# A change to a kernel

A Trainium2 kernel in raw Bass. Each change is traced through the code before it is run; then its result is given, and at the end why.

## The inputs

From the reference program:

~~~python
kernel_name = 'mk_gnn_resnorm_d4_gnn_r64_5759e9'
~~~

The reference program's inputs, by name, type and shape:

~~~text
x: float32 [100000, 32]
src: int32 [25000]
dst: int32 [25000]
edge_attr3_2x32: float32 [25000, 2, 32]
edge_attr_3: float32 [25000, 3]
edge_attr_32: float32 [25000, 32]
edge_weight: float32 [25000]
L0_gnn_w1: float32 [1, 64]
L0_gnn_b1: float32 [64]
L0_gnn_w2: float32 [64, 384]
L0_gnn_b2: float32 [384]
L2_gnn_W1: float32 [96, 64]
L2_gnn_b1: float32 [64]
L2_gnn_W2: float32 [64, 32]
L2_gnn_b2: float32 [32]
L3_gnn_W1: float32 [32, 32]
L3_gnn_b1: float32 [32]
L3_gnn_W2s: float32 [32, 64]
L3_gnn_b2s: float32 [64]
L3_gnn_W2d: float32 [32, 64]
L3_gnn_b2d: float32 [64]
L3_gnn_attn: float32 [1, 2, 32]
~~~

## The kernel

This version passes the check below. Parts that the changes do not touch are left out, as marked.

~~~python
from contextlib import ExitStack
from functools import partial
from math import pi, sqrt
import concourse.bass as bass
from concourse import mybir
N_NODES, FEAT = 100000, 32
N_EDGES = 25000
P = 128
T = -(-N_EDGES // P)
E_PAD = P * T
FULL = N_EDGES // T
EVEN = FULL // 16 * 16
# ... lines 13 to 15 left out
HI = -(-(N_NODES >> LOG_LO) // 16) * 16
# ... lines 17 to 26 left out
ENDS = 8
# ... lines 28 to 33 left out
SLOTS = 2
# ... lines 35 to 43 left out
EARLY = CHUNKS - 1
# ... lines 45 to 50 left out
D_ROWS = 60
D_CHUNKS = N_NODES // (P * D_ROWS)
D_TAIL = N_NODES - D_CHUNKS * P * D_ROWS
TAIL_P, TAIL_ROWS = D_TAIL // 4, 4
NODE_STEPS = 3
N_WEIGHT_LOADS = 20
UNIT_ROWS = 12
D_UNITS = D_ROWS // UNIT_ROWS
PLAIN = 2
X_SLOTS, XP_SLOTS = 2, 3
DST_FIRST = 1
COPIES_FIRST = (4, 2)
PAIRS_PER_COPY = 2
EW_SLOTS = 3
QUADS_AHEAD = 8
# ... lines 66 to 71 stand in the diff
    ALU, ACT, AX = mybir.AluOpType, mybir.ActivationFunctionType, mybir.AxisListType.X
    with ExitStack() as ctx:
        def sb(name, shape, dt=f32):
            return ctx.enter_context(nc.sbuf_tensor(name, shape, dt))
        def sem(name):
            return ctx.enter_context(nc.semaphore(name))
        def dram(name, shape, dt=f32):
            return nc.dram_tensor(name, shape, dt).ap()
        pos_table = dram("pos_table", (HI * P, 1))
# ... lines 81 to 90 left out
        def edge_rows(words, width):
            return words[:, 0:T * width].rearrange("p (t f) -> p t f", f=width)
# ... lines 93 to 101 left out
        def carver(of):
            at = [0]
            def carve(parts, *dims, dt=f32):
# ... lines 105 to 108 left out
                view = of[0:parts, at[0]:at[0] + words]
# ... lines 110 to 161 left out
        end_col = sb("end_col", [P, 32])
# ... lines 163 to 168 left out
        gw2 = sb("gw2", [HF + 1, 2 * HF])
        gtmp = sb("gtmp", [HF + 1, HF])
        attn_rep = sb("attn_rep", [P, HF])
        gw1 = sb("gw1", [P, P])
        gw3 = sb("gw3", [HF + 1, FEAT])
        gb1 = sb("gb1", [P, FEAT])
        gb1c = sb("gb1c", [P, FEAT])
        nodes_w = sb("nodes_w", [P, 2 * P])
        nodes_t = sb("nodes_t", [P, P])
# ... lines 178 to 183 stand in the diff
        src_rows = [sem(f"src_rows_{c}") for c in range(CHUNKS)]
        dst_rows = [sem(f"dst_rows_{c}") for c in range(CHUNKS)]
        pos_rows = sem("pos_rows")
        x_loaded, x_stored = [sem(f"x_loaded_{k}") for k in range(X_SLOTS)], [sem(f"x_stored_{k}") for k in range(XP_SLOTS)]
        node_pos_in, x_copied = sem("node_pos_in"), sem("x_copied")
        var_ready, std_ready = sem("var_ready"), sem("std_ready")
        centered, squared = sem("centered"), sem("squared")
        ends_ready, ends_turned = sem("ends_ready"), sem("ends_turned")
        carry_ready, carry_turned = sem("carry_ready"), sem("carry_turned")
# ... lines 193 to 203 left out
        msg_cleared = sem("msg_cleared")
        zeros_stored, count_ready, count_turned = sem("zeros_stored"), sem("count_ready"), sem("count_turned")
        short_ready = sem("short_ready")
        few_done, more_done, rest_done = sem("few_done"), sem("more_done"), sem("rest_done")
        hop_done, hop_more, hop_rest = sem("hop_done"), sem("hop_more"), sem("hop_rest")
        first_hop_ready, first_hop_out = sem("first_hop_ready"), sem("first_hop_out")
        sums2_in = [sem(f"sums2_in_{c}") for c in range(CHUNKS)]
        short_in = sem("short_in")
        acc_ready = sem("acc_ready")
        sums_in = [sem(f"sums_in_{c}") for c in range(CHUNKS)]
        n_loaded = [sem(f"n_loaded_{s}") for s in range(SLOTS)]
        n_turned, n_xt, n_mm = sem("n_turned"), sem("n_xt"), sem("n_mm")
        n_bank = sem("n_bank")
        n_var, n_std, n_z, n_zsq, n_out = sem("n_var"), sem("n_std"), sem("n_z"), sem("n_zsq"), sem("n_out")
        n_stored = [sem(f"n_stored_{s}") for s in range(SLOTS)]
        ea_in = sem("ea_in")
        e_cat, e_turned, e_catT = sem("e_cat"), sem("e_turned"), sem("e_catT")
        e_h, e_hT, e_v, e_vused = sem("e_h"), sem("e_hT"), sem("e_v"), sem("e_vused")
        a_cat, a_turned, a_catT, a_mm = sem("a_cat"), sem("a_turned"), sem("a_catT"), sem("a_mm")
        a_act, a_used = sem("a_act"), sem("a_used")
        quad_rows = [[sem(f"quad_rows_{k}_{s}") for s in range(SLOTS)] for k in (3, 4)]
        rf_in = [sem(f"rf_in_{s}") for s in range(SLOTS)]
        exp_req, exp_done = sem("exp_req"), sem("exp_done")
        res_mm, res_used = sem("res_mm"), sem("res_used")
# ... lines 228 to 251 left out
        x_in = cv(P, X_SLOTS, D_ROWS, FEAT)
        cv = carver(A_sum[:].rearrange("p t f -> p (t f)"))
        x_out = cv(P, XP_SLOTS, D_ROWS, FEAT + 1)
        cv = carver(work_flat)
        n_x = cv(P, SLOTS, D_ROWS, FEAT)
        n_o = cv(P, SLOTS, D_ROWS, FEAT)
        n_q = cv(P, SLOTS, D_ROWS, FEAT)
        n_s = cv(P, SLOTS * 4, D_ROWS)
        n_xT = small2[:].rearrange("p a t -> p (a t)")[:, 0:SLOTS * 3 * P].rearrange("p (s w) -> p s w", s=SLOTS)
        cv = carver(A_sum[:].rearrange("p t f -> p (t f)"))
        keys, top, top_i = cv(P, 3, T), cv(P, 3, TOP), cv(P, 3, TOP, dt=i32)
        kept, run, before, run_end, spare = cv(P, T), cv(P, T), cv(P, T), cv(P, T), cv(P, TOP)
# ... lines 264 to 271 left out
        unit = cv(P, T, 5)
# ... lines 273 to 308 left out
        def bcast(ap, n):
            return ap.unsqueeze(len(ap.shape)).to_broadcast(list(ap.shape) + [n])
# ... lines 311 to 314 left out
        def pipeline(eng, *steps, after={}, loop=False, head=0):
            lag = len(steps) - 1
            def turn(i, parity):
                for k, step in enumerate(steps):
                    if step is None or isinstance(i, int) and not 0 <= i - k < QUADS:
                        continue
                    step(i - k, (parity - k) % SLOTS)
            i = 0
            while i < QUADS + lag:
                end = min([t for t in after if t >= i] + [QUADS - 1]) + 1
                pairs = (end - i) // 2
                if loop and i > lag + head and i % 2 == 0 and pairs > 1:
                    with eng.Fori(i // 2, i // 2 + pairs) as pair:
                        turn(pair * 2, 0)
                        turn(pair * 2 + 1, 1)
                    i += 2 * pairs
                else:
                    turn(i, i % 2)
# ... lines 333 to 339 left out
        def quad_of(turn):
            if isinstance(turn, int) and turn < END_QUADS:
                return QUADS - END_QUADS + turn
            return turn - END_QUADS
# ... lines 344 to 349 left out
        HOOKS = dict(soft_max=12, exp_scores=13, weights=13, exp_rows=14, normalise=15, turn=16, take_turned=17, product=18,
                     take_product=19, sums=20, add=21, square=22, variance=23, root=24, scale=25)
        def in_time(hooks):
            after, late = {}, []
            last = QUADS + SLOTS - 1
            timed = [(CHUNK_QUADS * c + HOOKS[name], partial(part, c)) for name, part, chunks in hooks for c in chunks]
# ... lines 356 to 361 left out
        def in_turn(*steps):
            for i in range(CHUNKS + len(steps) - 1):
                for k, step in enumerate(steps):
# ... lines 365 to 371 left out
        NODE_PAIRS = [(0, 3, False), (3, 4, False), (4, 5, False), (5, D_CHUNKS // 2, True)]
        assert D_CHUNKS % 2 == 1 and D_UNITS % 2 == 1
        def node_chunks(eng, body, first, last, tail):
            if first == 0:
                body(0, 0, 0, P, D_ROWS)
                body(1, 0, 1, P, D_ROWS)
                first = 1
            if last > first:
                with eng.Fori(first, last) as i:
                    body(i * 2, i, 0, P, D_ROWS)
                    body(i * 2 + 1, i, 1, P, D_ROWS)
            if tail:
                body(D_CHUNKS - 1, D_CHUNKS // 2, 0, P, D_ROWS)
                body(D_CHUNKS, D_CHUNKS // 2, 1, TAIL_P, TAIL_ROWS)
        def node_rows(ap, c, parts):
            if parts == P:
                return ap[bass.ds(c * (P * D_ROWS), P * D_ROWS), :].rearrange("(p r) f -> p r f", p=P)
            return ap[D_CHUNKS * P * D_ROWS:N_NODES, :].rearrange("(p r) f -> p r f", p=parts)
        def node_units(slot, n_rows):
            if n_rows == TAIL_ROWS:
                return [(0, slot, TAIL_ROWS)]
            return [(j, (slot + j) % SLOTS, UNIT_ROWS) for j in range(D_UNITS)]
        block = ctx.enter_context(nc.Block())
        @block.sync
        def _(sp):
# ... lines 397 to 434 left out
            def x_parts(c):
                return (P, D_ROWS) if c < D_CHUNKS else (TAIL_P, TAIL_ROWS)
            def load_x(c):
                parts, n_rows = x_parts(c)
                if c >= X_SLOTS:
                    sp.wait_ge(x_copied, c - X_SLOTS + 1)
                sp.dma_start(x_in[0:parts, c % X_SLOTS, 0:n_rows, :], node_rows(x, c, parts)).then_inc(x_loaded[c % X_SLOTS], 16)
            def store_x(c):
                parts, n_rows = x_parts(c)
                sp.wait_ge(x_copied, c + 1)
                sp.dma_start(node_rows(x_pos, c, parts), x_out[0:parts, c % XP_SLOTS, 0:n_rows, :]
# ... lines 446 to 455 left out
            full_rows = D_CHUNKS * P * D_ROWS
            sp.dma_start(node_pos[:, 0:D_CHUNKS * D_ROWS].rearrange("p (c r) -> p c r", r=D_ROWS),
                         pos_table[0:full_rows, :].rearrange("(c p r) a -> p c (r a)", p=P, r=D_ROWS)).then_inc(node_pos_in, 16)
            sp.dma_start(node_pos[0:TAIL_P, D_CHUNKS * D_ROWS:D_CHUNKS * D_ROWS + TAIL_ROWS],
                         pos_table[full_rows:N_NODES, :].rearrange("(p r) a -> p (r a)", r=TAIL_ROWS)).then_inc(node_pos_in, 16)
            for c in range(D_CHUNKS + 1):
                store_x(c)
                if c + X_SLOTS <= D_CHUNKS:
                    load_x(c + X_SLOTS)
            def exchange(k, of, order=range(CHUNKS)):
                for i, c in enumerate(order):
                    sp.wait_ge(table_ready, parts_until(k) - CHUNKS + i + 1)
                    sp.dma_start(chunk(tables[k].rearrange(main3, t=T), c), chunk(of, c)).then_inc(table_stored, 16)
            def load_nodes(c, half, slot, parts, n_rows):
                sp.wait_ge(n_turned, c * D_UNITS + D_UNITS)
                sp.dma_start(n_x[0:parts, slot, 0:n_rows, :], node_rows(x, c, parts)).then_inc(n_loaded[slot], 16)
# ... lines 472 to 474 left out
            node_chunks(sp, load_nodes, 0, 1, False)
            exchange(0, tmp_wide)
            ahead = [1] + [last + 1 for _, last, _ in NODE_PAIRS[:2]] + [D_CHUNKS // 2]
            node_chunks(sp, load_nodes, ahead[0], ahead[1], False)
# ... lines 479 to 484 left out
            node_chunks(sp, load_nodes, ahead[1], ahead[2], False)
# ... lines 486 to 490 left out
            node_chunks(sp, load_nodes, ahead[2], ahead[3], True)
# ... lines 492 to 527 left out
        def _(pool):
# ... lines 529 to 594 left out
            for k in range(XP_SLOTS):
                pool.wait_ge(x_stored[k], 16 * len(range(k, D_CHUNKS + 1, XP_SLOTS)))
# ... lines 597 to 660 left out
            for k in (3, 4):
                pool.wait_ge(table_stored, 16 * parts_until(k))
                pool.wait_ge(gather_ok, k + 2)
                for q in range(QUADS):
# ... lines 665 to 673 left out
                    first = 4 * (quad_of(q) if k == 3 else q)
                    gather(lambda t: A_src[:, t, :], tables[k], pos_i, edge_limit, lambda t: here,
                           range(first, first + 4))
            for slot in range(SLOTS):
                pool.wait_ge(n_stored[slot], 16 * (D_CHUNKS // 2 + 1))
            for i, c in enumerate(LAST_ORDER):
# ... lines 680 to 686 left out
        def _(act):
# ... lines 688 to 693 left out
            def norm_steps(of, squares=A_sum, order=range(CHUNKS), scale=1.0 / FEAT, bias=eps_t):
                base = done["norm"] * CHUNKS
                done["norm"] += 1
                def square(i):
                    act.wait_ge(f_centered, base + i + 1)
                    nc.scalar.activation(chunk(squares, order[i]), chunk(of, order[i]), ACT.Square).then_inc(f_squared, 1)
# ... lines 700 to 706 left out
            def next_square(of):
                done["square"] += 1
                act.wait_ge(centered, done["square"])
                nc.scalar.activation(A_sum[:], of[:], ACT.Square).then_inc(squared, 1)
# ... lines 711 to 722 left out
            def copy_x(c):
                parts, n_rows = (P, D_ROWS) if c < D_CHUNKS else (TAIL_P, TAIL_ROWS)
                to = x_out[0:parts, c % XP_SLOTS, 0:n_rows, :]
# ... lines 726 to 731 left out
                nc.scalar.copy(to[:, :, FEAT], node_pos[0:parts, c * D_ROWS:c * D_ROWS + n_rows])
                nc.scalar.copy(to[:, :, 0:FEAT], x_in[0:parts, c % X_SLOTS, 0:n_rows, :]).then_inc(x_copied, 1)
            act.wait_ge(ew_turned, 1)
            nc.scalar.copy(ew_rows[:, 0, :], banks[0][:, 0:P])
            nc.scalar.copy(ew_rows[0:T - P, 1, :], banks[1][0:T - P, 0:P]).then_inc(ew_copied, 1)
# ... lines 737 to 746 left out
            copies = list(range(D_CHUNKS + 1))
# ... lines 748 to 760 left out
                nc.scalar.activation(hidT[:, u % PAIRS_DEEP, :], ew_all[:, q % EW_SLOTS, slot * 2 * P:(slot + 1) * 2 * P], ACT.Relu,
                                     bias=b1col[:], scale=w1col[:]).then_inc(hid_ready, 1)
                if slot == 1 and q + EW_SLOTS < QUADS:
                    act.wait_ge(hid_ready, u + 1 + PAIRS_DEEP)
                    load_ew(q + EW_SLOTS)
                if copies and u % PAIRS_PER_COPY == 1:
                    copy_x(copies.pop(0))
            norm(A_dst, ONE_VAR / FEAT, one_eps)
            act.wait_ge(gather_ok, 2)
# ... lines 770 to 776 stand in the diff
                slot, parts, u = unit_sizes(c, j)
# ... lines 778 to 794 stand in the diff
                var, dev = n_s[0:parts, 4 * slot, 0:n_rows], n_s[0:parts, 4 * slot + 1, 0:n_rows]
                def node_root(k, scale, eps):
                    act.wait_ge(n_var, c * 2 + k)
                    nc.scalar.activation(dev, var, ACT.Sqrt, scale=scale, bias=eps[0:parts]).then_inc(n_std, 1)
                def node_square(half):
                    rows = slice(half * (n_rows // 2), (half + 1) * (n_rows // 2))
                    act.wait_ge(n_z, 2 * c + half + 1)
                    nc.scalar.activation(n_q[0:parts, slot, rows, :], n_o[0:parts, slot, rows, :],
                                         ACT.Square).then_inc(n_zsq, 1)
                def node_store():
                    node_root(2, 1.0 / FEAT, eps_t)
                    act.wait_ge(n_out, c + 1)
                    act.dma_start(node_rows(out, c, parts), n_o[0:parts, slot, 0:n_rows, :]).then_inc(n_stored[slot], 16)
                return [lambda: node_root(1, THREE_VAR / FEAT, three_eps), lambda: node_square(0), lambda: node_square(1),
                        node_store]
            def nodes(first, last_pair, tail):
                chunks = list(range(2 * first, 2 * last_pair)) + ([D_CHUNKS - 1, D_CHUNKS] if tail else [])
# ... lines 812 to 826 stand in the diff
            next_root(1.0)
            for window in NODE_PAIRS[1:]:
                nodes(*window)
            next_square(A_src)
            next_root(TWO_VAR / FEAT, two_eps)
            next_root(THREE_VAR / FEAT, three_eps)
            norm(A_dst)
            for slot in range(SLOTS):
                act.wait_ge(n_stored[slot], 16 * (D_CHUNKS // 2 + 1))
            act.sem_inc(e_catT, SLOTS)
            act.sem_inc(e_hT, SLOTS)
            def copy_turned(q, slot):
                act.wait_ge(e_turned, q + (1 + SLOTS))
                act.wait_ge(e_h, q + 1)
                nc.scalar.copy(catT[:, slot, :], banks[slot][0:96, :]).then_inc(e_catT, 1)
# ... lines 842 to 863 left out
            def copy_turned3(q, slot):
                act.wait_ge(a_turned, q + (1 + SLOTS))
                act.wait_ge(a_mm, q + 1)
                nc.scalar.copy(catT3[:, slot, :], banks[slot][0:HF + 1, :]).then_inc(a_catT, 1)
            def slope(q, slot):
# ... lines 869 to 873 left out
                nc.scalar.copy(A_dst[:, bass.ds(q * 4, 4), :], banks[4 + slot][:, 0:P].rearrange("p (t f) -> p t f", f=FEAT)
# ... lines 875 to 890 left out
            def take_turned(width, n):
                act.wait_ge(msg_turned, n)
                if width > 512:
                    nc.scalar.copy(msgT[:, 512:width], banks[7][:, 0:width - 512])
                width = min(width, 512)
                nc.scalar.copy(msgT[:, 0:width], banks[6][:, 0:width]).then_inc(msg_T, 1)
            def take_product(columns, n):
                act.wait_ge(msg_mm, n)
                to = A_msg[:, columns, :].rearrange("p t f -> p (t f)")
                width = min(to.shape[1], 512)
                if to.shape[1] > 512:
                    nc.scalar.copy(to[:, 512:], banks[7][:, 0:to.shape[1] - 512])
                nc.scalar.copy(to[:, 0:width], banks[6][:, 0:width]).then_inc(msg_out, 1)
            def take_sums(c):
# ... lines 905 to 911 left out
                nc.scalar.copy(run_same[:, :, 1:], mid(same[:, columns_of(c)], FEAT))
                nc.scalar.copy(sums_rows[:, 16:], banks[7][:, 0:MSG - 512].rearrange("p (t f) -> p t f", f=FEAT))
                nc.scalar.copy(sums_rows[:, 0:16], banks[6][:].rearrange("p (t f) -> p t f", f=FEAT)).then_inc(msg_out, 1)
            def columns_of(c):
                return slice(c * GATHER_CHUNK, (c + 1) * GATHER_CHUNK)
            first, early = slice(0, ENDS), range(EARLY)
# ... lines 918 to 936 left out
            with act.Else():
# ... lines 938 to 951 left out
                take_product(first, EARLY + 2)
# ... lines 953 to 958 left out
        def _(pe):
            def turn(out_ap, in_ap, n):
                return nc.tensor.transpose(out_ap, in_ap, ident[0:n, 0:n])
            seams = {"n": 0}
            def seam(width):
                seams["n"] += 1
                pe.wait_ge(ends_ready, 3 + seams["n"])
                turn(banks[6][0:width, 0:P], end_col[:, 0:width], P).then_inc(ends_turned, 1)
                pe.wait_ge(carry_ready, seams["n"])
                turn(banks[7][:, 0:width], seam_shift[0:width, :], width).then_inc(carry_turned, 1)
            pe.wait_ge(consts_ready, 1)
            half = HI // 2
            pe.wait_ge(digits_ready, 1)
            for h in range(2):
                nc.tensor.matmul(banks[6 + h][:, 0:half], zero_hot[:], iota16[:, 0:half], start=True, stop=False)
            pe.sem_inc(onehots_used, HIST_SLOTS)
            for i in range(T // GATHER_CHUNK):
                for k in range(HIST_UNITS):
# ... lines 977 to 979 left out
                    for j in range(2):
                        for h in range(2):
                            last = nc.tensor.matmul(banks[6 + h][:, 0:half], lo_hot[:, 2 * slot + j, :],
                                                    hi_hot[:, 2 * slot + j, h * half:(h + 1) * half],
                                                    start=False, stop=False)
                    last.then_inc(onehots_used, 1)
            for h in range(2):
                last = nc.tensor.matmul(banks[6 + h][:, 0:half], zero_hot[:], iota16[:, 0:half], start=False, stop=True)
            last.then_inc(counted, 1)
            pe.wait_ge(loaded_edges, 96)
            turn(banks[0][:, 0:P], ew[:, 0:P], P)
            turn(banks[1][0:T - P, 0:P], ew[:, P:T], P).then_inc(ew_turned, 1)
            pe.wait_ge(count_copied, 1)
            for h in range(2):
                of = node_count[:, h * half:(h + 1) * half]
                nc.tensor.matmul(banks[2 + h][:, 0:half], upto, of, start=True, stop=True)
                last = nc.tensor.matmul(banks[4 + h][:, 0:half], all_ones, of, start=True, stop=True)
            last.then_inc(summed, 1)
            pe.wait_ge(pos_f_ready, 1)
            for k in range(7):
                n = min(P, HI - k * P)
                last = turn(banks[4 + k // 4][0:n, (k % 4) * P:(k % 4 + 1) * P], pos_f[:, k * P:k * P + n], P)
# ... lines 1002 to 1006 left out
            turn(banks[6][0:1, 0:P], end_col[:, 0:1], P).then_inc(ends_turned, 1)
# ... lines 1008 to 1021 left out
                                                w2fold[:], start=True, stop=True)
                    last.then_inc(radial_ready, 1)
            for i in range(SHORT_AFTER * GATHER_CHUNK // 4):
                radial_pair(i)
            pe.wait_ge(count_ready, 1)
            turn(banks[6][0:1, P:2 * P], most_edges[:], P)
            turn(banks[6][0:1, 0:P], spare[:, 0:1], P).then_inc(count_turned, 1)
            for i in range(SHORT_AFTER * GATHER_CHUNK // 4, QUADS):
                radial_pair(i)
# ... lines 1031 to 1061 stand in the diff
                    pe.wait_ge(count_ready, 2)
                    turn(banks[6][0:1, 0:P], end_col[:, 0:1], P).then_inc(count_turned, 1)
            seam(32)
            pe.sem_inc(e_turned, SLOTS)
            pe.sem_inc(e_h, SLOTS)
            pe.sem_inc(e_v, SLOTS)
            def turn_cat(q, slot):
                pe.wait_ge(e_cat, q + 1)
                pe.wait_ge(e_catT, q + 1)
                for j in range(4):
                    last = turn(banks[slot][0:96, j * P:(j + 1) * P], cat[:, slot, j, :], P)
# ... lines 1073 to 1091 left out
            def turn_cat3(q, slot):
                pe.wait_ge(a_cat, q + 1)
                pe.wait_ge(a_catT, q + 1)
                for j in range(4):
                    last = turn(banks[slot][0:HF + 1, j * P:(j + 1) * P], cat3[:, slot, j, :], P)
# ... lines 1097 to 1110 left out
            def turn_messages(first_column, n_quads, n):
# ... lines 1112 to 1114 left out
                for k in range(n_quads):
                    t = first_column + 4 * k
                    last = turn(banks[6 + k // 4][:, k % 4 * P:(k % 4 + 1) * P],
# ... lines 1118 to 1126 left out
            after, late = in_time([("turn", lambda c: turn_messages(c * GATHER_CHUNK, CHUNK_QUADS, c + 1), early),
# ... lines 1128 to 1143 left out
        def _(v):
            ends_reg = []
            count = {"norm": 0, "seq": 0, "root": 0, "square": 0, "ends": 0, "turned": 0, "carry": 0}
            def step(ins):
                count["seq"] += 1
                ins.then_inc(dve_seq, 1)
                v.wait_ge(dve_seq, count["seq"])
# ... lines 1151 to 1161 left out
            def total(o, a, op=ALU.add):
                return v.tensor_reduce(out=o, in_=a, axis=AX, op=op)
# ... lines 1164 to 1168 left out
            def norm_steps(a, make, finish, squares=A_sum, order=range(CHUNKS), centered=False):
                base = count["norm"] * CHUNKS
                count["norm"] += 1
                def center(i):
# ... lines 1173 to 1177 left out
                    step(total(chunk(stat, c), chunk(a, c)))
                    step(ts(chunk(stat, c), chunk(stat, c), -1.0 / FEAT, ALU.mult))
                    tt(chunk(a, c), chunk(a, c), bcast(chunk(stat, c), FEAT), ALU.add).then_inc(f_centered, 1)
                def variance(i):
                    c = order[i]
                    v.wait_ge(f_squared, base + i + 1)
                    total(chunk(stat, c), chunk(squares, c)).then_inc(f_var, 1)
# ... lines 1185 to 1192 left out
            def seam(to, width, state_row, carry_row, mask, op0, op1, first, back=False, columns=None):
                e = 0 if back else to.shape[1] - 1
                count["ends"] += 1
                done(v.tensor_copy(end_col[:, 0:width], to[:, e, :]), ends_ready, count["ends"])
                v.wait_ge(ends_turned, count["ends"])
                w = slice(0, width)
                flip = slice(None, None, -1) if back else slice(None)
                step(v.tensor_tensor_scan(out=seam_state[w, flip], data0=rows[w, state_row, flip],
                                          data1=banks[6][w, 0:P][:, flip], initial=first, op0=op0, op1=op1))
                edge = P - 1 if back else 0
                step(v.memset(seam_shift[w, edge:edge + 1], first))
# ... lines 1204 to 1211 left out
                def add_carry(at):
                    for f in range(width):
                        last = stt(to[:, at, f], mask[:, at], carry[:, f:f + 1], to[:, at, f], op0, op1)
                    step(last)
                def add_carry_few(at):
                    by_mask = carried[:, :, w]
                    step(tt(by_mask, bcast(mask[:, at], width), mid(carry[:, w], ENDS), op0))
# ... lines 1219 to 1229 left out
            def scan(to, of, mask, op0, op1, first, back=False):
                flip = slice(None, None, -1) if back else slice(None)
                for f in range(of.shape[2]):
                    last = v.tensor_tensor_scan(out=to[:, flip, f], data0=mask[:, 0:of.shape[1]][:, flip], data1=of[:, flip, f],
                                                initial=first, op0=op0, op1=op1)
# ... lines 1235 to 1274 left out
            for h, at in enumerate(halves):
# ... lines 1276 to 1279 left out
            for h, at in enumerate(halves):
# ... lines 1281 to 1301 left out
            for k, e in enumerate((T - 1, 0)):
# ... lines 1303 to 1314 left out
            total(end_col[:, 2:3], in_first[:])
            step(total(end_col[:, 3:4], in_final[:]))
            count["ends"] += 1
            done(tt(end_col[:, 0:1], end_col[:, 2:3], end_col[:, 3:4], ALU.max), ends_ready, count["ends"])
            v.wait_ge(ends_turned, count["ends"])
            step(total(end_col[0:1, 1:2], banks[6][0:1, 0:P], ALU.max))
            step(v.tensor_copy(n_ends[:], end_col[0:1, 1:2]))
# ... lines 1322 to 1330 left out
            step(total(most_edges[:], std[:], ALU.max))
            v.wait_ge(loaded_edges, 96)
            step(tt(rel_sq, rel_t, rel_t, ALU.mult))
            root(total(stat[:], rel_sq))
            for to, of in ((0, 1), (1, 2), (2, 0), (3, 1), (4, 2)):
                ins = tt(unit[:, :, to], rel_t[:, :, of], std[:], ALU.mult)
# ... lines 1337 to 1366 left out
            for w, n in ((gw1, P), (gw3, HF + 1)):
                step(total(end_col[0:n, 0:1], w[0:n, :]))
                step(ts(end_col[0:n, 0:1], end_col[0:n, 0:1], -1.0 / FEAT, ALU.mult))
                if w is gw3:
                    step(ts(gw3[:], gw3[:], end_col[0:n, 0:1], ALU.add))
                else:
                    for k in range(4):
                        q = slice(32 * k, 32 * k + 32)
                        ins = ts(gw1[q, q], gw1[q, q], end_col[q, 0:1], ALU.add)
                    step(ins)
            step(total(end_col[:, 0:1], gb1[:]))
            step(ts(end_col[:, 0:1], end_col[:, 0:1], -1.0 / FEAT, ALU.mult))
            step(ts(gb1c[:], gb1[:], end_col[:, 0:1], ALU.add))
# ... lines 1380 to 1383 left out
            def make_short():
# ... lines 1385 to 1417 left out
                done(total(spare[:, 0:1], kept), count_ready, 1)
                v.wait_ge(count_turned, 1)
                step(total(spare[0:1, 8:10], banks[6][0:1, 0:2 * P].rearrange("p (a b) -> p a b", a=2), ALU.max))
# ... lines 1421 to 1469 left out
            for c in range(CHUNKS):
# ... lines 1471 to 1473 left out
                n3 = unit[:, cols, 0:3].unsqueeze(2).to_broadcast([P, GATHER_CHUNK, 8, 3])
                a4 = vec_a.rearrange("p t (v i) -> p t v i", i=3)
                def n_rows(k):
                    return bcast(unit[:, cols, k:k + 3], 8)
# ... lines 1478 to 1485 left out
                step(total(ff[:, :, 8:16], a4))
                step(tt(crossed, n_rows(1), f_rows(2), ALU.mult))
                step(tt(a4r, n_rows(2), f_rows(1), ALU.mult))
                step(tt(crossed, crossed, a4r, ALU.subtract))
                for i in range(GATHER_CHUNK // 4):
                    for slot in range(SLOTS):
# ... lines 1492 to 1496 left out
                        at, two = bass.ds(t_in, 2), all_banks[:, first_bank:first_bank + 2, :]
# ... lines 1498 to 1508 left out
                    for slot in range(SLOTS):
                        v.wait_ge(radial_used, i * 2 + (c * GATHER_CHUNK // 2 + slot + 1 + PAIRS_DEEP))
                        at, mine = bass.ds(i * 4 + 2 * slot, 2), prod[:, 2 * slot:2 * slot + 2, :]
                        total(path_sums[:, at, :], mine.rearrange("p j (a b) -> p j a b", b=16)).then_inc(prod_used, 1)
                v.wait_ge(prod_used, (c + 1) * GATHER_CHUNK // 2 + SLOTS)
                n_first = unit[:, cols, 0:3].unsqueeze(2).to_broadcast([P, GATHER_CHUNK, 8, 3])
# ... lines 1515 to 1536 left out
            def nodes(c, half, slot, parts, n_rows):
                n_unit = len(node_units(slot, n_rows))
                def s(k):
                    return n_s[0:parts, 4 * slot + k, 0:n_rows]
                o, q = n_o[0:parts, slot, 0:n_rows, :], n_q[0:parts, slot, 0:n_rows, :]
                var, dev, r = s(0), s(1), s(2)
                def nroot(k, ins):
                    done(ins, n_var, c * 2 + k)
                    v.wait_ge(n_std, c * 2 + k)
                    nstep(v.reciprocal(r, dev))
                n_in = [0]
                def nstep(ins):
                    n_in[0] += 1
# ... lines 1550 to 1556 stand in the diff
                    tt(o[:, rows, :], o[:, rows, :], mid(gb1c[0:parts], n_rows // 2), ALU.add).then_inc(n_z, 1)
                v.wait_ge(n_zsq, 2 * c + 1)
                total(var[:, halves[0]], q[:, halves[0], :])
                v.wait_ge(n_zsq, 2 * c + 2)
                nroot(2, total(var[:, halves[1]], q[:, halves[1], :]))
                assert n_in[0] == NODE_STEPS
                done(tt(o, o, bcast(r, FEAT), ALU.mult), n_out, c + 1)
            n = v.value_load(n_short[0:1, 0:1], min_val=0, max_val=T)
            def first_hop(width):
                a_sum, by = A_sum[:, 0:width, :], bcast(dinv_short[:, 0:width], FEAT)
                v.tensor_copy(idx_next[:], msg_wide[:, :, FEAT].bitcast(i32))
                step(scan(a_sum, msg_wide[:, 0:width, 0:FEAT], same_short, ALU.mult, ALU.add, 0.0))
                seam(a_sum, FEAT, 0, 1, in_first_short, ALU.mult, ALU.add, 0.0)
                done(tt(a_sum, a_sum, by, ALU.mult), first_hop_ready, 1)
                tt(tmp_wide[:, 0:width, 0:FEAT], a_sum, by, ALU.mult)
            def second_list():
                step(v.tensor_copy(idx_f, idx_next[:, 0:FEW]))
                step(ts(kept2, idx_f, SKIP / 2, ALU.is_lt))
                step(tt(kept2, kept2, ends_row, ALU.max))
                step(v.memset(kept2[:, 0:1], 1.0))
                done(total(end_col[:, 0:1], kept2), count_ready, 2)
                ts(keys2[:, 0, :], slot_key, 32767.0, ALU.add)
                step(ts(idx_f, idx_f, 32767.0, ALU.min))
                step(tt(keys2[:, 0, :], keys2[:, 0, :], idx_f, ALU.subtract))
                step(scan1(run2, kept2, same_short[:, 0:FEW]))
                step(ts(flag2, run2, 1.0, ALU.is_equal))
                step(stt(flag2, edges_in, 2.0, flag2, ALU.mult, ALU.add))
                tt(keys2[:, 1, :], slot_key, flag2, ALU.add)
                step(tt(keys2[:, 2, :], slot_key, end_column, ALU.add))
                step(tt(keys2, keys2, mid(kept2, 3), ALU.mult))
                step(scan1(row2, kept2, slot_ones))
                step(ts(row2, row2, row_base[:], ALU.add, float(-1 - SKIP), ALU.add))
                step(ts(run2, run2, 0.0, ALU.is_gt))
                step(tt(row2, row2, run2, ALU.mult))
                ts(tmp_wide[:, 0:FEW, FEAT].bitcast(i32), row2, float(SKIP), ALU.add)
                for r in range(FEW2 // 8):
                    at = slice(8 * r, 8 * r + 8)
                    for k in range(3):
                        ins = v.max(out=top2[:, k, at], in_=keys2[:, k, :])
                    step(ins)
                    for k in range(3):
                        ins = v.match_replace(out=keys2[:, k, :], in_to_replace=top2[:, k, at], in_values=keys2[:, k, :],
                                              imm_value=0.0)
                    step(ins)
                step(v.tensor_copy(top2_i, top2))
                few = slice(0, FEW2)
                step(ts(bits2, top2_i[:, 0, :], 32767, ALU.bitwise_and))
# ... lines 1604 to 1634 left out
                v.tensor_copy(dinv2[:, few], std[:, few])
                v.tensor_copy(idx2[:, few], idx2_new)
                step(v.memset(msg_wide[:, few, :], 0.0))
                v.memset(msg_wide[:, few, FEAT].bitcast(i32), SKIP).then_inc(gather_ok, 1)
                done(v.tensor_copy(stat[:, few], dinv2[:, few]), table_ready, parts_until(1))
            def second_hop(width, to_table):
                acc, by = A_tmp[:, 0:width, :], bcast(dinv2[:, 0:width], FEAT)
                v.tensor_copy(idx2[:, 0:width], msg_wide[:, 0:width, FEAT].bitcast(i32))
                step(scan(acc, msg_wide[:, 0:width, 0:FEAT], same2, ALU.mult, ALU.add, 0.0))
                if width == FEW2:
                    v.memset(A_msg[:, 0:width, :], 0.0).then_inc(gather_ok, 1)
                seam(acc, FEAT, 0, 1, in_first2, ALU.mult, ALU.add, 0.0)
                step(tt(acc, acc, by, ALU.mult))
                done(tt(to_table, acc, by, ALU.mult), table_ready, parts_until(2))
                if width == T:
                    v.wait_ge(table_stored, 16 * parts_until(2))
                    v.memset(A_msg[:, 0:width, :], 0.0).then_inc(gather_ok, 1)
            def third_hop(width):
                acc, msg, by = A_tmp[:, 0:width, :], A_msg[:, 0:width, :], bcast(dinv2[:, 0:width], FEAT)
                step(scan(msg, msg, same2, ALU.mult, ALU.add, 0.0))
                seam(msg, FEAT, 0, 1, in_first2, ALU.mult, ALU.add, 0.0)
                step(tt(msg, msg, by, ALU.mult))
                done(tt(acc, acc, msg, ALU.add), acc_ready, 1)
            node_chunks(v, nodes, *NODE_PAIRS[0])
            v.wait_ge(few_done, 16 * FEWEST)
            v.wait_ge(short_in, 1)
            v.wait_ge(msg_cleared, 1)
            before_it = dict(count)
            seq_after = count["seq"] + 100
            with v.If(n > FEW):
                first_hop(T)
                step(v.memset(stat[:], 1.0))
                done(v.memset(end_col[:, 0:1], float(T)), count_ready, 2)
                v.sem_inc(dve_seq, seq_after - count["seq"])
            count.update(before_it)
            with v.Else():
                first_hop(FEW)
                second_list()
                v.sem_inc(dve_seq, seq_after - count["seq"])
            assert count["seq"] < seq_after
            count.update(before_it)
            for name in ("ends", "carry"):
                count[name] += 1
            count["seq"] = seq_after
            v.wait_ge(count_turned, 2)
            step(total(end_col[0:1, 1:2], banks[6][0:1, 0:P], ALU.max))
            root(v.tensor_copy(n_short2[:], end_col[0:1, 1:2]))
            n2 = v.value_load(n_short2[0:1, 0:1], min_val=0, max_val=T)
            before_it = dict(count)
            seq_after = count["seq"] + 10
            with v.If(n2 > FEW2):
                use_short_list()
                v.sem_inc(dve_seq, seq_after - count["seq"])
            count.update(before_it)
            with v.Else():
                use_second_list()
                v.sem_inc(dve_seq, seq_after - count["seq"])
            count["seq"] = seq_after
            for k, hop in ((1, lambda width: second_hop(width, A_msg[:] if width == T else A_msg[:, FEW:FEW + FEW2, :])),
                           (2, third_hop)):
                node_chunks(v, nodes, *NODE_PAIRS[k])
# ... lines 1696 to 1703 left out
            node_chunks(v, nodes, *NODE_PAIRS[3])
            step(total(stat[:], A_src[:]))
# ... lines 1706 to 1717 left out
            done(total(stat[:], A_sum[:]), var_ready, count["root"])
# ... lines 1719 to 1736 left out
            for slot in range(SLOTS):
                v.wait_ge(n_stored[slot], 16 * (D_CHUNKS // 2 + 1))
# ... lines 1739 to 1742 left out
            def bring_rows(turn, slot):
                q = quad_of(turn)
                v.wait_ge(e_turned, turn + 1)
                v.tensor_copy(cat[:, slot, :, 32:64], quad(A_sum, q))
                v.tensor_copy(cat[:, slot, :, 64:96], quad(A_tmp, q))
                v.wait_ge(quad_rows[0][slot], turn * 32 + (64 - 32 * slot))
                tt(cat[:, slot, :, 0:32], quad(A_src, q), bcast(r1[:, bass.ds(q * 4, 4)], FEAT), ALU.mult).then_inc(e_cat, 1)
            def take(turn, slot):
                q = quad_of(turn)
                starts = isinstance(turn, int) and turn in (0, END_QUADS)
                rows_q = A_src[:, bass.ds(q * 4, 4), :]
                tt(rows_q, rows_q, bcast(r3[:, bass.ds(q * 4, 4)], FEAT), ALU.mult)
                v.wait_ge(e_v, turn + (1 + SLOTS))
                for j in range(4):
# ... lines 1757 to 1764 left out
                    done(ins, e_vused, turn * 4 + (j + 1 + 4 * SLOTS))
# ... lines 1766 to 1819 left out
            def score(q, slot):
# ... lines 1821 to 1827 left out
                total(quad_max[:, slot], en_rf, ALU.max)
                done(tt(leaky[:, slot], leaky[:, slot], mid(attn_rep[:], 4), ALU.mult), a_weighed, q + 1)
                tt(en_rf, en_rf, bcast(quad_max[:, slot], FEAT), ALU.subtract)
                total(quad(pair_a, q), leaky[:, slot].rearrange("p t (h f) -> p t h f", h=HEADS)).then_inc(a_used, 1)
            def forward(to, of, mask, lo, hi, op0, op1, first):
                for h in range(HEADS):
                    so_far = to[:, lo - 1, h:h + 1] if lo else first
# ... lines 1835 to 1848 left out
            def normalise(rows, columns, sums_to, n):
                v.wait_ge(w_exp, n)
                step(total(sums_to, heads(rows)))
# ... lines 1852 to 1920 left out
            first, early, by_chunk = slice(0, ENDS), range(EARLY), []
# ... lines 1922 to 1927 left out
            with v.If(long_reg > ENDS):
# ... lines 1929 to 1946 left out
                for n, c in enumerate((EARLY, *early)):
# ... lines 1948 to 1962 left out
            with v.Else():
# ... lines 1964 to 1977 left out
                normalise(first_rows, first, alpha[:, GATHER_CHUNK:, :], EARLY + 2)
                add_up(at, EARLY + 1)
                add_up(first, EARLY + 2)
# ... lines 1981 to 2004 left out
~~~

## The check

Each version is built for the chip and then run in the instruction-level simulator with its race detector on. The run must end, and the outputs must be finite and agree with the reference within bounds. A version can fail by a data race, a semaphore race, a deadlock, NaN or inf, wrong values, a read of memory that it has not written, or a refusal by the build. The simulator fills memory that was never written with NaN and refuses most reads of bytes that still belong to an earlier tile.

## Change 1, to the kernel above

~~~diff
--- before.py
+++ after.py
@@ -66,6 +66,8 @@
 SLACK_PAIRS, PAIRS_CAP = 14, 84
 SLACK_HOTS = 30
 PAIRS_DEEP = 3
+NODE_DEEP, NODE_LAG = 3, 2
+UNIT_WORDS = UNIT_ROWS * FEAT
 def gnn_kernel(nc, x, src, dst, r_feat, rel, edge_attr, edge_weight, w1, b1, w2, b2,
                m_w1, m_b1, m_w2, m_b2, g_w1, g_b1, g_w2s, g_b2s, g_w2d, g_b2d, attn, out):
     f32, i32, f16 = mybir.dt.float32, mybir.dt.int32, mybir.dt.float16
@@ -178,6 +180,12 @@
         zero_hot = sb("zero_hot", [P, P], f16)
         all_banks = ctx.enter_context(nc.psum_tensor("bank", [P, 8, 512], f32))
         banks = [all_banks[:, b, :] for b in range(8)]
+        node_banks = all_banks[:].rearrange("p b w -> p (b w)")
+        def node_turned(s):
+            return node_banks[:, s * UNIT_WORDS:(s + 1) * UNIT_WORDS]
+        def node_products(u, w):
+            at = (SLOTS + u % NODE_DEEP * 2 + w) * UNIT_WORDS
+            return node_banks[:, at:at + UNIT_WORDS]
         loaded_dst, loaded_src, loaded_edges = sem("loaded_dst"), sem("loaded_src"), sem("loaded_edges")
         loaded_w, pads_ready = sem("loaded_w"), sem("pads_ready")
         pool_seq, consts_ready, dve_seq = sem("pool_seq"), sem("consts_ready"), sem("dve_seq")
@@ -770,7 +778,7 @@
             nc.scalar.copy(msg_wide[:, FEW:T, 0:FEAT], same[:, 0:1].unsqueeze(2).to_broadcast([P, T - FEW, FEAT])).then_inc(msg_cleared, 1)
             next_root(1.0)
             act.sem_inc(n_xt, SLOTS)
-            act.sem_inc(n_bank, SLOTS)
+            act.sem_inc(n_bank, NODE_DEEP)
             def unit_sizes(c, j):
                 return c % SLOTS, P if c < D_CHUNKS else TAIL_P, c * D_UNITS + j
             def bring_rows(c, j, s, nr):
@@ -778,17 +786,17 @@
                 width = (nr // 4) * parts
                 act.wait_ge(n_turned, u + (1 + SLOTS * D_UNITS))
                 act.wait_ge(n_mm, u + 1)
-                nc.scalar.copy(n_xT[:, s, 0:width], banks[s][:, 0:width]).then_inc(n_xt, 1)
+                nc.scalar.copy(n_xT[:, s, 0:width], node_turned(s)[:, 0:width]).then_inc(n_xt, 1)
             def take_products(c, j, s, nr):
                 slot, parts, u = unit_sizes(c, j)
                 n, r = nr * FEAT, j * UNIT_ROWS
                 act.wait_ge(n_mm, u + (1 + SLOTS))
                 nc.scalar.activation(n_q[0:parts, slot, r:r + nr, :].rearrange("p r f -> p (r f)"),
-                                     banks[2 + s][0:parts, 0:n], ACT.Square)
+                                     node_products(u, 0)[0:parts, 0:n], ACT.Square)
                 if j == 0 and c >= SLOTS:
                     act.wait_ge(n_stored[slot], c // SLOTS * 16)
                 nc.scalar.copy(n_o[0:parts, slot, r:r + nr, :].rearrange("p r f -> p (r f)"),
-                               banks[4 + s][0:parts, 0:n]).then_inc(n_bank, 1)
+                               node_products(u, 1)[0:parts, 0:n]).then_inc(n_bank, 1)
             def node_norms(c):
                 slot = c % SLOTS
                 parts, n_rows = (P, D_ROWS) if c < D_CHUNKS else (TAIL_P, TAIL_ROWS)
@@ -812,15 +820,16 @@
                 units = [(c, *unit) for c in chunks
                          for unit in node_units(c % SLOTS, D_ROWS if c < D_CHUNKS else TAIL_ROWS)]
                 norms = []
-                for i in range(len(units) + 1):
+                for i in range(len(units) + NODE_LAG):
                     if i < len(units):
                         bring_rows(*units[i])
                     if norms:
                         norms.pop(0)()
-                    if i:
-                        take_products(*units[i - 1])
-                    if i and (i == len(units) or units[i][0] != units[i - 1][0]):
-                        norms += node_norms(units[i - 1][0])
+                    k = i - NODE_LAG
+                    if k >= 0:
+                        take_products(*units[k])
+                        if k + 1 == len(units) or units[k + 1][0] != units[k][0]:
+                            norms += node_norms(units[k][0])
                 for part in norms:
                     part()
             nodes(*NODE_PAIRS[0])
@@ -1031,31 +1040,37 @@
             seam(32)
             pe.sem_inc(n_mm, SLOTS)
             pe.sem_inc(n_turned, SLOTS * D_UNITS)
-            def nodes(c, half, slot, parts, n_rows):
-                pe.wait_ge(n_loaded[slot], half * 16 + 16)
-                units = node_units(slot, n_rows)
-                def turn_rows(j, s, nr):
+            def nodes(first, last_pair, tail):
+                chunks = list(range(2 * first, 2 * last_pair)) + ([D_CHUNKS - 1, D_CHUNKS] if tail else [])
+                units = [(c, *unit) for c in chunks
+                         for unit in node_units(c % SLOTS, D_ROWS if c < D_CHUNKS else TAIL_ROWS)]
+                def turn_rows(c, j, s, nr):
+                    slot, parts = c % SLOTS, P if c < D_CHUNKS else TAIL_P
+                    if j == 0:
+                        pe.wait_ge(n_loaded[slot], c // SLOTS * 16 + 16)
                     pe.wait_ge(n_xt, c * D_UNITS + (j + 1))
                     for k in range(nr // 4):
                         r = j * UNIT_ROWS + 4 * k
-                        last = turn(banks[s][:, k * parts:(k + 1) * parts],
+                        last = turn(node_turned(s)[:, k * parts:(k + 1) * parts],
                                     n_x[0:parts, slot, r:r + 4, :].rearrange("p r f -> p (r f)"), parts)
                     last.then_inc(n_turned, 1)
-                turn_rows(*units[0])
-                for j, s, nr in units:
-                    if j + 1 < len(units):
-                        turn_rows(*units[j + 1])
-                    u = c * D_UNITS + j
+                def products(c, j, s, nr):
+                    parts, u = P if c < D_CHUNKS else TAIL_P, c * D_UNITS + j
                     pe.wait_ge(n_xt, u + (1 + SLOTS))
                     pe.wait_ge(n_bank, u + 1)
                     for k in range(nr // 4):
                         for w in range(2):
-                            last = nc.tensor.matmul(banks[2 + 2 * w + s][0:parts, k * P:(k + 1) * P],
+                            last = nc.tensor.matmul(node_products(u, w)[0:parts, k * P:(k + 1) * P],
                                                     n_xT[:, s, k * parts:(k + 1) * parts],
                                                     nodes_w[:, w * P:(w + 1) * P], start=True, stop=True)
                     last.then_inc(n_mm, 1)
+                turn_rows(*units[0])
+                for i, unit in enumerate(units):
+                    if i + 1 < len(units):
+                        turn_rows(*units[i + 1])
+                    products(*unit)
             for first, last_pair, tail in NODE_PAIRS:
-                node_chunks(pe, nodes, first, last_pair, tail)
+                nodes(first, last_pair, tail)
                 if not tail:
                     seam(32)
                 if first == 0:
@@ -1550,7 +1565,7 @@
                     ins.then_inc(node_seq, 1)
                     v.wait_ge(node_seq, c * NODE_STEPS + n_in[0])
                 halves = [slice(half * (n_rows // 2), (half + 1) * (n_rows // 2)) for half in range(2)]
-                v.wait_ge(n_bank, c * D_UNITS + (n_unit + SLOTS))
+                v.wait_ge(n_bank, c * D_UNITS + (n_unit + NODE_DEEP))
                 nroot(1, total(var, q))
                 nstep(tt(o, o, bcast(r, FEAT), ALU.mult))
                 for rows in halves:
~~~

### Trace

1. The hunks, in order.
 - Constants: `NODE_DEEP, NODE_LAG = 3, 2`, `UNIT_WORDS` = 12·32 = 384.
 - PSUM views: `node_banks` flattens 8×512 to 4096 words. `node_turned(s)` and `node_products(u, w)` replace `banks[s]`, `banks[2 + s]`, `banks[4 + s]`.
 - ACT seed: `n_bank` starts at 3 instead of 2.
 - ACT `bring_rows` and `take_products` read the new views.
 - ACT `nodes` loop: products are taken two units late instead of one.
 - PE `nodes`: a Python list of units over a whole window replaces `Fori`. The `n_loaded` wait moves to j == 0, and turning runs ahead across chunks.
 - DVE: the `n_bank` target uses `NODE_DEEP`.

2. PSUM map in words. Turned 0: 0–383; turned 1: 384–767. Products for u%3 = 0: 768–1151 and 1152–1535; for 1: 1536–1919 and 1920–2303; for 2: 2304–2687 and 2688–3071. The end is 3072, which is banks 0–5, so the seams' banks 6 and 7 stay clear. In banks of 512: turned 0 lies in bank 0; turned 1 lies in bank 0 (384–511) and bank 1 (0–255); products 0 run from bank 1 word 256 to the end of bank 2; products 1 fill bank 3 and bank 4 words 0–255; products 2 fill the rest of bank 4 and bank 5.

3. Does any matmul cross a bank? Each write is 128 words wide at a multiple of 128, and 512 is four of those. The tail writes 40 or 128 words from a unit's start. None crosses. ACT reads of 384 words can span two banks; the Trainium skill's advanced-details page says trn2 allows one instruction to read several PSUM banks.

4. Does `start=True` in a shared bank harm a partial sum? Each product is one matmul with `start=True, stop=True`, so only status bits are cleared and nothing is accumulating. Data of neighbours stays.

5. Counts, first trips. Seeds: `n_xt` 2, `n_mm` 2, `n_turned` 10, `n_bank` 3. PE turn(0) needs `n_xt` ≥ 1 and turn(1) needs ≥ 2, both free. Products(0) needs `n_xt` ≥ 3, which is bring(0), and `n_bank` ≥ 1, free. ACT bring(0) needs `n_turned` ≥ 11 and `n_mm` ≥ 1. ACT bring(1) needs 12, bring(2) needs turn(2) and `n_mm` ≥ 3, i.e. products(0). Then take(0) needs `n_mm` ≥ 3. PE products(3) needs `n_bank` ≥ 4, i.e. take(0). Nothing circular.

6. Middle trip, u = 20: turn(20) waits `n_xt` ≥ 21, bring(18). Bring(20) waits `n_mm` ≥ 21, products(18), so slot s of `n_xT` is free. Products(20) waits `n_bank` ≥ 21, take(17), which used the same u%3 = 2. Every byte reuse has its own wait.

7. Last trips. D_CHUNKS = 13, with 160 tail rows on 40 partitions. Chunk 13 has one unit, u = 65. DVE waits 65 + 1 + 3 = 69, and 3 + 66 takes make 69. The ACT loop runs to len + 1, so the last two takes happen; chunk 12's norms enter when k + 1 is of another chunk, chunk 13's at the end. Unit parity: u%2 = (5c + j)%2 = (c + j)%2 = s.

8. Does the moved load wait hang? PE now needs chunk c+1 loaded before the last products of c. `load_nodes` for c+1 waits `n_turned` ≥ 5(c+1) + 5, which with the seed of 10 means chunk c−1 is turned. That has already happened. Chunk 2's load follows `exchange(0, tmp_wide)`; its table parts are made in DVE lines left out ahead of the first node window, so that point is not fully shown. `c // SLOTS * 16 + 16` equals the old `half * 16 + 16`, for chunk 12 too: 112.

9. `n_q` and `n_o` reuse: norms for c enter ACT's queue after its last take and run one per trip, four parts over the next chunk's five units. Thus `node_store` of c, which waits `n_out`, precedes the first take of c+2, and that take's copy also waits `n_stored[slot]`. Closed.

10. Bank sharing between engines is the remaining question. Before, slots 0 and 1 of the turned rows had separate banks, and likewise the products. Now follow u = 0 and 1. ACT executes `nc.scalar.copy(n_xT[:, s, 0:width], node_turned(s)[:, 0:width])` on words 0–383 of bank 0 as soon as `n_turned` is 11. PE at once runs `turn_rows` for unit 1, whose wait `n_xt` ≥ 2 is met by the seed. Its first transpose, k = 0, writes `node_turned(1)[:, 0:128]` = words 384–511: bank 0 on all 128 partitions. What orders these? Turn(1) waits for nothing that bring(0) increments, and bring(0) waits for no later turn. The bytes differ, but the bank and quadrants are the same.

11. Does it recur? Turn(3) waits only for bring(1), while bring(2) reads bank 0: same again. Also, take(0) reads words 768–1151, starting in bank 1, while turn(3) writes words 512–767 of bank 1; turn(3) needs `n_xt` ≥ 4, bring(1), not take(0). Products(1) fill bank 4 words 0–255 and products(2) fill its words 256–511; take(1) reads one while PE may write the other, since products(2) waits only for bring(2) and `n_bank` ≥ 3, the seed.

12. The Trainium skill's PSUM page says a TensorE write and a ScalarE read in one bank and quadrant at the same time raise `PSUM_COLLISION` even on disjoint columns, and that hardware does not arbitrate; a guard must go by bank, not by address. Only address reuse is guarded here.

13. Weighing. Semaphore arithmetic, depth, operand shapes and window edges hold. The unordered pair of bring(0) and turn(1) in bank 0 is met in the first node units and recurs throughout. The forecast is a PSUM bank conflict between PE and ACT. The main doubt is whether the detector judges by bank or only by bytes; by bytes alone every reuse is ordered.

Verdict before the run: it fails with a data race (chance of passing: 35 in 100).

### Result

The version failed with a data race.

~~~text
PsumBankConflict: PSUM bank conflict (core 0): Activation READ(bank) and the earlier PE WRITE(bank) both use PSUM bank 0, partitions 0-31, and nothing orders them: the earlier instruction is PE instruction #622 and engine Activation is only synchronized with PE instructions through #621.
Prior Instruction I-6901 :  PE Matmult wait:S[n_xt]>=2 out=[dt.float32@bank_set+384:[[4096, 128], [1, 128]]] in=[dt.float32@ident_set:[[128, 128], [1, 128]], dt.float32@work_set+384:[[12544, 128], [1, 128]]] start_tensor_calc=True stop_tensor_calc=True is_transpose=True tile_size=(128, 128) tile_position=(0, 0) 
Current Instruction I-3841 : ACT TensorCopy wait:S[n_mm]>=1 out=[dt.float32@small2_set:[[784, 128], [1, 384]]] in=[dt.float32@bank_set:[[4096, 128], [1, 384]]]  update:S[n_xt]++1
~~~

## Trying a fix

Steps 10 and 11 found this. ACT I-3841, bring of unit 0, reads bank 0 words 0-383; PE I-6901, #622, turns unit 1 into word 384 with only `n_xt` >= 2, while ACT is synchronized through #621. A repair needs whole banks: `banks[s]` and six product banks. Three product slots then include the seams' banks 6 and 7, so DVE must release those before each node window.

~~~diff
--- before.py
+++ after.py
@@ -68,5 +68,4 @@
 PAIRS_DEEP = 3
 NODE_DEEP, NODE_LAG = 3, 2
-UNIT_WORDS = UNIT_ROWS * FEAT
 def gnn_kernel(nc, x, src, dst, r_feat, rel, edge_attr, edge_weight, w1, b1, w2, b2,
                m_w1, m_b1, m_w2, m_b2, g_w1, g_b1, g_w2s, g_b2s, g_w2d, g_b2d, attn, out):
@@ -181,10 +180,8 @@
         all_banks = ctx.enter_context(nc.psum_tensor("bank", [P, 8, 512], f32))
         banks = [all_banks[:, b, :] for b in range(8)]
-        node_banks = all_banks[:].rearrange("p b w -> p (b w)")
         def node_turned(s):
-            return node_banks[:, s * UNIT_WORDS:(s + 1) * UNIT_WORDS]
+            return banks[s]
         def node_products(u, w):
-            at = (SLOTS + u % NODE_DEEP * 2 + w) * UNIT_WORDS
-            return node_banks[:, at:at + UNIT_WORDS]
+            return banks[SLOTS + u % NODE_DEEP * 2 + w]
         loaded_dst, loaded_src, loaded_edges = sem("loaded_dst"), sem("loaded_src"), sem("loaded_edges")
         loaded_w, pads_ready = sem("loaded_w"), sem("pads_ready")
@@ -222,5 +219,5 @@
         n_loaded = [sem(f"n_loaded_{s}") for s in range(SLOTS)]
         n_turned, n_xt, n_mm = sem("n_turned"), sem("n_xt"), sem("n_mm")
-        n_bank = sem("n_bank")
+        n_bank, n_seam_free = sem("n_bank"), sem("n_seam_free")
         n_var, n_std, n_z, n_zsq, n_out = sem("n_var"), sem("n_std"), sem("n_z"), sem("n_zsq"), sem("n_out")
         n_stored = [sem(f"n_stored_{s}") for s in range(SLOTS)]
@@ -1070,5 +1067,6 @@
                         turn_rows(*units[i + 1])
                     products(*unit)
-            for first, last_pair, tail in NODE_PAIRS:
+            for window, (first, last_pair, tail) in enumerate(NODE_PAIRS):
+                pe.wait_ge(n_seam_free, window + 1)
                 nodes(first, last_pair, tail)
                 if not tail:
@@ -1671,4 +1669,5 @@
                 step(tt(msg, msg, by, ALU.mult))
                 done(tt(acc, acc, msg, ALU.add), acc_ready, 1)
+            v.sem_inc(n_seam_free, 1)
             node_chunks(v, nodes, *NODE_PAIRS[0])
             v.wait_ge(few_done, 16 * FEWEST)
@@ -1708,4 +1707,5 @@
             for k, hop in ((1, lambda width: second_hop(width, A_msg[:] if width == T else A_msg[:, FEW:FEW + FEW2, :])),
                            (2, third_hop)):
+                v.sem_inc(n_seam_free, 1)
                 node_chunks(v, nodes, *NODE_PAIRS[k])
                 v.wait_ge(hop_done, 16 * FEWEST2 * k)
@@ -1717,4 +1717,5 @@
                 with v.Else():
                     hop(FEW2)
+            v.sem_inc(n_seam_free, 1)
             node_chunks(v, nodes, *NODE_PAIRS[3])
             step(total(stat[:], A_src[:]))
~~~

Turned rows own banks 0-1 and products banks 2-7, so the `n_xt`, `n_mm` and `n_bank` waits order every bank reuse. A later seam waits for `ends_ready`, which follows all takes through DVE's `n_bank` wait; `n_seam_free` orders the next products after DVE's seam reads. The semaphore seeds precede the new PE wait, so no cycle shows. Risks are a left-out DVE dependence, an unfinished seam read at `v.sem_inc`, and the semaphore total. Chance of passing: 80 in 100.

The patched version passed the check.

The run bears out the repair: no bank conflict is left and no second fault showed. Whole banks are one repair and not a need, as the try put it: waits that order each pair of accesses by two engines in a shared bank would also answer the rule. The patched version was not run on a chip. It cures the fault, since each turned slot and product buffer has a whole bank, and keeps three-deep products and the lag of two. It gives up PE starting a node window, its turns included, before DVE reaches it. No run tested `n_seam_free` alone, so its need is not proven; that DVE's seam reads of bank 7 are finished there rests partly on left-out lines.

## Why change 1 failed

The deciding rule is on the Trainium skill's PSUM page: two engines in one bank × quadrant must be ordered, even on different columns. Before the change `banks[s]`, `banks[2 + s]` and `banks[4 + s]` gave each slot its own bank, so the waits that guarded reuse of a slot's bytes guarded its bank as well.

A chip would be harmed where the accesses overlap: the page reports error 1004 and mostly wrong data for colliding readers (this kernel not run there).

The trace in hindsight. The forecast was right. Step 10 decided it, and step 12 holds with it. The result settles the doubt in step 13: for two different engines in PSUM, the detector judges by bank and quadrant, not by bytes alone. The further overlaps of step 11, in banks 1 and 4, follow from the printed waits but no run shows them; the patched version has none of them, since each piece has a whole bank. Step 8 left the order around `exchange(0, tmp_wide)` to lines not printed; the patch does not touch those loads, and its run ended without a deadlock.

To carry over. When PSUM buffers are repacked so that two pieces can share a 512-word fp32 bank, list the bank of every piece and check that any two accesses by different engines (PE, ACT, DVE) in one bank and quadrant are ordered, reads included, even where their columns differ.
